# A change to a kernel

A Trainium2 kernel in raw Bass. Each change is traced through the code before it is run; then its result is given, and at the end why.

## The inputs

From the reference program:

~~~python
kernel_name = 'mk_recurrent_d1_jaxref_r8_0c49fc'
~~~

The reference program's inputs, by name, type and shape:

~~~text
L0_attn_x: float32 [2, 512, 512]
L0_attn_wq_a: float32 [192, 512]
L0_attn_q_norm_w: float32 [192]
L0_attn_wq_b: float32 [6144, 192]
L0_attn_wkv_a: float32 [128, 512]
L0_attn_kv_norm_w: float32 [64]
L0_attn_wkv_b: float32 [8192, 64]
L0_attn_wo: float32 [512, 4096]
L0_ffn_W_base: float32 [512, 512]
L0_ffn_b_base: float32 [512]
L0_ffn_W_router: float32 [8, 512]
L0_ffn_lora_A: float32 [8, 16, 512]
L0_ffn_lora_B: float32 [8, 512, 16]
~~~

## The kernel

This version passes the check below. Parts that the changes do not touch are left out, as marked.

~~~python
import concourse.bass as bass
from concourse import mybir
from contextlib import ExitStack
f32 = mybir.dt.float32
f32r = mybir.dt.float32r
f16 = mybir.dt.float16
bf16 = mybir.dt.bfloat16
u32 = mybir.dt.uint32
ALU = mybir.AluOpType
ACT = mybir.ActivationFunctionType
AX = mybir.AxisListType
P = 128
B, S, D = 2, 512, 512
NT = B * S // P
KD = D // P
NH, NOPE, ROPE, VD = 32, 128, 64, 128
QL, KL = 192, 64
NE, R = 8, 16
EPS_LN, EPS_RMS = 1e-5, 1e-6
LORA_SCALE = 32.0 / 16.0
NQ = S // P
GT = 2
HP = 2
NP = NH // HP
GP = 2
NI = NP // GP
UPI = GP * B * HP
NU = NI * UPI
SPI = UPI * NQ
NN = NU * NQ
OPI = GP * B
NO = NI * OPI
C1 = QL + KL + ROPE + NE * R + NE
cQ, cC, cK, cH, cL = 0, QL, QL + KL, QL + KL + ROPE, QL + KL + ROPE + NE * R
PS = 1024.0
MASKED = -1e37
GV = 2
LEAD, LAG = 3, 4
PIECES = 4
NB = 4
CONSTS = 8
wQ = 0
wR = wQ + HP * 256
wK = wR + 2 * HP * ROPE
WAF = wK + HP * KL
wV = 0
wO = wV + HP * KL
WMF = wO + HP * D
def fillers(it, s):
    pair, uu, qt = it * GP + s // 16, (s % 16) // 4, s % 4
    out = []
    if qt == 2 and UPI * it + s // 4 + 3 < NU:
        out.append(("q", UPI * it + s // 4 + 3))
    if uu == 0 and qt == 3 and pair + 1 < NP:
        out.append(("A", pair + 1))
    if s % 8 == 5 and OPI * it + s // 8 >= 1:
        out.append(("OT", OPI * it + s // 8 - 1))
    if s in (4, 5) and it == 0:
        out.append(("HT", s - 4))
    if s in OUT_STEPS:
        out.append(("out", NT * (it - 1) + OUT_STEPS.index(s)) if it else ("ffn", OUT_STEPS.index(s)))
    if s in M_STEPS:
        out.append(("M", GP * it + M_STEPS.index(s)))
    return out
OUT_STEPS = [7, 8, 11, 12, 15, 16, 17, 20]
M_STEPS = [24, 27]
SWAP = [i ^ 1 for i in range(32)]
START = [("A", 0), ("q", 0), ("q", 1), ("q", 2)]
DRAIN = [("out", NT * (NI - 1) + t) for t in range(NT)]
DRAIN.insert(4, ("OT", NO - 1))
RING = {}
for _item in START + [i for it in range(NI) for s in range(SPI) for i in fillers(it, s)] + DRAIN:
    RING[_item] = len(RING)
ORDER = list(RING)
DR = {_item: _n + 1 for _n, _item in enumerate(i for i in ORDER if i[0] != "q")}
RPI = sum(len(fillers(1, s)) for s in range(SPI))
DPI = RPI - UPI
def first_block(n):
    return (n % NQ) * 2 if n % 2 else 0
BLOCKS = [2 * (1 + 2), 2 * (3 + 4)]
def W(it, value, rate):
    return value if isinstance(it, int) else it * rate + (value - rate)
def attention_kernel(nc, x, w1, wb, lbt, wp, qw, kvw, bb, cosq, sinq, cosk, sink, identd, maskd,
                     iotad, out):
    ctx = ExitStack()
    with ctx:
        def sb(name, shape, dt=f32):
            return ctx.enter_context(nc.sbuf_tensor(name, shape, dt))
        def sem(name):
            return ctx.enter_context(nc.semaphore(name))
        bank = [ctx.enter_context(nc.psum_tensor(f"bank{i}", [P, 512], f32)) for i in range(8)]
        sBank, tBank, oBank, rBank = bank[0:4], bank[2:4], bank[4:6], bank[6:8]
        ident = sb("ident", [P, P])
        mask = sb("mask", [P, S], bf16)
        CQ = sb("CQ", [P, S])
        SQ = sb("SQ", [P, S])
        CK = sb("CK", [P, NQ, ROPE])
        SK = sb("SK", [P, NQ, ROPE])
# ... lines 99 to 101 left out
        kvs = sb("kvs", [P, 1])
        bbb = sb("bbb", [P, D])
        iota = sb("iota", [P, NE])
        lbT = sb("lbT", [P, D])
        kTh, kTl = sb("kTh", [P, B * S], f32r), sb("kTl", [P, B * S], f32r)
        ch, cl = sb("ch", [P, NT, KL], f16), sb("cl", [P, NT, KL], f16)
# ... lines 108 to 110 left out
        WA = [Wbuf[:, i * WAF:(i + 1) * WAF] for i in range(2)]
        WM = [Wbuf[:, 2 * WAF + i * WMF:2 * WAF + (i + 1) * WMF] for i in range(2)]
        with ExitStack() as early:
            wbh, wbl = (early.enter_context(nc.sbuf_tensor(n, [P, KD, D], f32r)) for n in ("wbh", "wbl"))
        acc = sb("acc", [P, NT, D])
        xTh, xTl = sb("xTh", [P, KD, B * S], f32r), sb("xTl", [P, KD, B * S], f32r)
        hwT = sb("hwT", [P, NT, P])
        w1raw = Wbuf[:, 0:KD * C1].rearrange("p (k c) -> p k c", k=KD)
        wbraw = Wbuf[:, KD * D:2 * KD * D].rearrange("p (k c) -> p k c", k=KD)
        QWh = [sb(f"QWh{i}", [P, 2, HP, P], f32r) for i in range(2)]
        QWl = [sb(f"QWl{i}", [P, 2, HP, P], f32r) for i in range(2)]
        q32 = [sb(f"q32_{i}", [P, S]) for i in range(2)]
        qs = [sb(f"qs{i}", [P, S]) for i in range(2)]
        PN = [sb(f"probsHL{i}", [P, BLOCKS[i % 2] * P], f16) for i in range(4)]
        PT = [sb(f"probsT{i}", [P, BLOCKS[i % 2], P], f16) for i in range(4)]
        nmax = sb("nmax", [P, 8])
        sums = sb("sums", [P, 4, NQ * HP])
        rinv = sb("rinv", [P, 2, NQ * HP])
        s_x = [sem(f"x{t}") for t in range(NT)]
        s_const, s_kconst, s_wbd = sem("constants_loaded"), sem("latent_constants_loaded"), sem("wb_loaded")
        s_w1d = [sem(f"w1_half{i}_loaded") for i in range(2)]
        s_wa = [sem(f"query_weights{i}_loaded") for i in range(2)]
# ... lines 133 to 141 left out
        s_ms = sem("mean_squares_ready")
        s_qk, s_qkh, s_qkl = sem("kcqn_psum"), sem("kcqn_high"), sem("kcqn_low")
        s_pool = sem("gpsimd_chain")
        s_ed, s_ex = sem("router_gap_ready"), sem("router_exp")
        s_hw, s_wt = sem("lora_hidden_ready"), sem("expert_weights_ready")
        s_sig, s_g = sem("sigmoid_ready"), sem("gate_ready")
        s_full, s_drained = sem("filler_psum"), sem("filler_drained")
        s_hi = sem("filler_high")
        s_wrh, s_wr = sem("rope_weights_high"), sem("rope_weights_split")
        s_sw = [sem(f"q_swapped{i}") for i in range(2)]
        s_qc, s_qv, s_qa, s_qh, s_ql = sem("q_copied"), sem("q_sin"), sem("q_roped"), sem("q_high"), sem("q_low")
        s_S, s_max, s_exp = sem("scores"), sem("row_max"), sem("row_exp")
        s_ph, s_pl = sem("probs_high"), sem("probs_low")
        s_T = [sem(f"probs_transposed{i}") for i in range(4)]
        s_PV, s_ri, s_o = sem("latent_out"), sem("row_sums_inverted"), sem("latent_out_normed")
        s_acc0 = sem("acc_zeroed")
        s_fin, s_fm, s_fx, s_xr, s_out = (sem("attn_out_final"), sem("gated"), sem("residual_added"),
                                          sem("x_reloaded"), sem("stored"))
        s_last = sem("last_tile_done")
        s_base, s_based = sem("base_psum"), sem("base_drained")
        def unit_of(n):
            return n // NQ
        start_ctx = ExitStack()
        def st(name, shape, dt=f32):
            return start_ctx.enter_context(nc.sbuf_tensor(name, shape, dt))
        w1h, w1l = st("w1h", [P, KD, C1], f32r), st("w1l", [P, KD, C1], f32r)
# ... lines 168 to 181 left out
        topi = st("topi", [P, NT, 8], u32)
        idx = st("idx", [P, NT, 2])
        gap = st("gap", [P, NT])
        eg = st("eg", [P, NT])
        p12 = st("p12", [P, 2, NT])
        oh = st("oh", [P, 2, NT, NE])
        kvw_s = st("kvw_s", [P, KL])
        hw = st("hw", [P, NT, NE * R])
        start_ctx.close()
        qh = [sb(f"qh{i}", [P, S], f32r) for i in range(4)]
        ql = [sb(f"ql{i}", [P, S], f32r) for i in range(4)]
        sig = [t[:, :] for t in q32 + qs + [CQ, SQ, bbb, lbT]]
        osb = [sb(f"osb{i}", [P, NQ, P]) for i in range(2)]
        OTh, OTl = sb("OTh", [P, GP, B * S], f32r), sb("OTl", [P, GP, B * S], f32r)
        Mh, Ml = sb("Mh", [P, GP, D], f32r), sb("Ml", [P, GP, D], f32r)
        block = ctx.enter_context(nc.Block())
        x_t = x.rearrange("b (q p) d -> p (b q) d", p=P)
        out_t = out.rearrange("b (q p) d -> p (b q) d", p=P)
        xres = [Wbuf[:, t * D:(t + 1) * D] for t in range(NT)]
        @block.sync
        def _(sp):
            def load_x(t):
                if t >= 4:
                    sp.wait_ge(s_xn, t - 3)
                sp.dma_start(xin[t % 4][:, :], x_t[:, t, :]).then_inc(s_x[t], 16)
# ... lines 207 to 215 left out
            def load(p, which, j):
                if which == "A":
                    c, n = j * WAF // PIECES, WAF // PIECES
                    sp.dma_start(WA[p % 2][:, c:c + n], wp[p, :, c:c + n]).then_inc(s_wa[p % 2], 16)
                else:
                    c, n = j * WMF // PIECES, WMF // PIECES
                    sp.dma_start(WM[p % 2][:, c:c + n], wp[p, :, WAF + c:WAF + c + n]).then_inc(s_wm[p % 2], 16)
            def load_all(p, which):
                for j in range(PIECES):
                    load(p, which, j)
            sp.wait_ge(s_w1l, 2)
            load_all(0, "A")
            for dst, src in ((CQ, cosq), (SQ, sinq), (mask, maskd), (iota, iotad), (lbT, lbt)):
                sp.dma_start(dst[:], src).then_inc(s_const, 16)
            sp.dma_start(bbb[:, :], bb.partition_broadcast(P)).then_inc(s_const, 16)
            for h in range(HP):
                sp.dma_start(kvcol[h * KL:(h + 1) * KL, :], kvw.rearrange("(c a) -> c a", a=1)).then_inc(s_const, 16)
            load_all(1, "A")
            sp.wait_ge(s_wbl, KD)
            load_all(0, "M")
            load_all(1, "M")
            sp.wait_ge(s_drained, DR["A", 0])
            sp.wait_ge(s_wr, 1)
            load_all(2, "A")
            def swap(u):
                i = u % 2
                sp.wait_ge(s_qc, u + 1)
                sp.dma_start(qs[i][KL:P:2, :], q32[i][KL + 1:P:2, :]).then_inc(s_sw[i], 16)
                sp.dma_start(qs[i][KL + 1:P:2, :], q32[i][KL:P:2, :]).then_inc(s_sw[i], 16)
            def transpose_probs(m):
                sp.wait_ge(s_pl, 2 * m + 2)
                if m >= 4:
                    sp.wait_ge(s_PV, 2 * m - 6)
                sp.dma_start_transpose(PT[m % 4][:, :, :], PN[m % 4][:, :]).then_inc(s_T[m % 4], 16)
            for n in range(NN):
                if n % 2 == 0:
                    transpose_probs(n // 2)
                for kind, p in fillers(n // SPI, n % SPI):
                    if kind == "q":
                        swap(p)
                for j in range(PIECES):
                    g = n - 3 - j
                    for kind, p in fillers(g // SPI, g % SPI) if g >= 0 else ():
                        if kind in ("A", "M") and p + 2 < NP:
                            if j == 0:
                                sp.wait_ge(s_drained, DR[kind, p])
                                if kind == "A":
                                    sp.wait_ge(s_wr, p + 1)
                            load(p + 2, kind, j)
            sp.wait_ge(s_drained, DR["M", NP - 1])
            sp.dma_start(Wbuf[:, :].rearrange("p (t d) -> p t d", t=NT), x_t).then_inc(s_xr, 16)
            for t in range(NT):
                if t < NT - 1:
                    sp.wait_ge(s_fx, t + 1)
                else:
                    sp.wait_ge(s_last, 1)
                sp.dma_start(out_t[:, t, :], acc[:, t, :]).then_inc(s_out, 16)
            sp.wait_ge(s_out, 16 * NT)
        @block.tensor
        def _(pe):
            pe.wait_ge(s_id, 16)
            three = ((0, 0), (0, 1), (1, 0))
            def x_transposes(t):
                pe.wait_ge(s_xn, t + 1)
                if t >= 2:
                    pe.wait_ge(s_xl, t - 1)
                for k in range(KD):
                    mm = pe.transpose(bank[t % 2][:, k * P:(k + 1) * P], xn[t % 2][:, k * P:(k + 1) * P], ident[:, :])
                mm.then_inc(s_xt, 1)
            def project(t):
# ... lines 286 to 289 left out
                for k in range(KD):
                    if t == 0 and k % 2 == 0:
                        pe.wait_ge(s_w1l, k // 2 + 1)
                    for a, b in three:
# ... lines 294 to 297 left out
            def key_query_transposes(t):
                if t % GT == 0:
                    g = t // GT
                    pe.wait_ge(s_kc, g + 1)
                    pe.wait_ge(s_qn, g + 1)
                    pe.wait_ge(s_qd, g + 1)
                if t >= 2:
                    pe.wait_ge(s_qkl, t - 1)
                for j, src in enumerate((kc[:, t, :], qn[:, t, 0:P], qn[:, t, P:2 * P])):
                    mm = pe.transpose(bank[4 + t % 2][:, j * P:(j + 1) * P], src, ident[:, :])
                mm.then_inc(s_qk, 1)
            def ring_slot(it, item):
                r = RING[item]
                if r >= 2:
                    kind, i = ORDER[r - 2]
                    if kind == "q":
                        pe.wait_ge(s_qc, W(it, i + 1, UPI))
                    else:
                        pe.wait_ge(s_drained, W(it, DR[kind, i], DPI))
                return rBank[r % 2]
            def absorb(it, p):
                dst = ring_slot(it, ("A", p))
                pe.wait_ge(s_wa[p % 2], W(it, 16 * PIECES * (p // 2 + 1), 16 * PIECES * GP // 2))
                w = WA[p % 2]
                for c in range(2):
                    for h in range(HP):
                        o = (c * HP + h) * KL
                        mm = pe.matmul(dst[:, o:o + KL], w[:, wQ + h * 256 + c * P:wQ + h * 256 + (c + 1) * P],
                                       w[:, wK + h * KL:wK + (h + 1) * KL], start=True, stop=True)
                mm.then_inc(s_full, 1)
            def query(it, u):
                p, b, h = u // 4, (u // 2) % 2, u % 2
                dst = ring_slot(it, ("q", u))
                if u % 4 == 0:
                    pe.wait_ge(s_drained, W(it, DR["A", p], DPI))
                    pe.wait_ge(s_wr, W(it, p + 1, GP))
                h_, l_ = QWh[p % 2], QWl[p % 2]
                cols = slice(b * S, (b + 1) * S)
                work = ((h_, 0, R1), (h_, 0, R2), (l_, 0, R1), (h_, 1, R3), (l_, 1, R3))
                for n, (w, c, r) in enumerate(work):
                    mm = pe.matmul(dst[:, :], w[:, c, h, :], r[:, cols], start=(n == 0), stop=(n == 4))
                mm.then_inc(s_full, 1)
            def merge(it, p):
                dst = ring_slot(it, ("M", p))
                pe.wait_ge(s_wm[p % 2], W(it, 16 * PIECES * (p // 2 + 1), 16 * PIECES * GP // 2))
                w = WM[p % 2]
                for h in range(HP):
                    mm = pe.matmul(dst[h * KL:(h + 1) * KL, :], w[:, wV + h * KL:wV + (h + 1) * KL],
                                   w[:, wO + h * D:wO + (h + 1) * D], start=True, stop=True)
                mm.then_inc(s_full, 1)
            def out_transposes(it, ob):
                dst = ring_slot(it, ("OT", ob))
                pe.wait_ge(s_o, W(it, ob + 1, OPI))
                for q in range(NQ):
                    mm = pe.transpose(dst[:, q * P:(q + 1) * P], osb[ob % 2][:, q, :], ident[:, :])
                mm.then_inc(s_full, 1)
            def out_project(it, ot):
                g, t = ot // NT, ot % NT
                dst = ring_slot(it, ("out", ot))
                if t % NQ == 0:
                    pe.wait_ge(s_drained, W(it, DR["OT", OPI * (g + 1) - 2 + t // NQ], DPI))
                n = 0
                for j in range(GP):
                    for a, b in three:
                        mm = pe.matmul(dst[:, :], (OTh, OTl)[a][:, j, t * P:(t + 1) * P], (Mh, Ml)[b][:, j, :],
                                       start=(n == 0), stop=(n == 3 * GP - 1))
                        n += 1
                mm.then_inc(s_full, 1)
            def lora_transposes(it, g):
                dst = ring_slot(it, ("HT", g))
                pe.wait_ge(s_hw, 1)
                for j in range(4):
                    mm = pe.transpose(dst[:, j * P:(j + 1) * P], hw[:, 4 * g + j, :], ident[:, :])
                mm.then_inc(s_full, 1)
            def base_products(dst, t, last):
                n, tok = 0, slice(t * P, (t + 1) * P)
                for k in range(KD):
                    for a, b in three:
                        mm = pe.matmul(dst[:, :], (xTh, xTl)[a][:, k, tok], (wbh, wbl)[b][:, k, :],
                                       start=(n == 0), stop=(last and n == 3 * KD - 1))
                        n += 1
                return mm
            def base(t):
                if t == 0:
                    pe.wait_ge(s_wbl, KD)
                    pe.wait_ge(s_prc, NT)
                if t >= 2:
                    pe.wait_ge(s_based, t - 1)
                base_products(tBank[t % 2], t, True).then_inc(s_base, 1)
            def linear(it, t):
                dst = ring_slot(it, ("ffn", t))
                if t == 0:
                    pe.wait_ge(s_drained, DR["HT", 1])
                if t >= NB:
                    base_products(dst, t, False)
                pe.matmul(dst[:, :], hwT[:, t, :], lbT[:, :], start=(t < NB), stop=True).then_inc(s_full, 1)
            fill = {"HT": lora_transposes, "ffn": linear, "A": absorb, "q": query, "M": merge, "OT": out_transposes, "out": out_project}
            def scores(it, n):
                u, qt = unit_of(n), n % NQ
                b = (u // 2) % 2
                if qt == 0:
                    pe.wait_ge(s_ql, W(it, u + 1, UPI))
                w = (qt + 1) * P
                dst = sBank[n % 4]
                if n >= 4:
                    pe.wait_ge(s_pl, W(it, n - 3, SPI))
                for m, (a, k) in enumerate(((qh, kTh), (qh, kTl), (ql, kTh))):
                    mm = pe.matmul(dst[:, 0:w], a[u % 4][:, qt * P:(qt + 1) * P], k[:, b * S:b * S + w],
                                   start=(m == 0), stop=(m == 2))
                mm.then_inc(s_S, 1)
            def times_latents(it, n):
                u, qt = unit_of(n), n % NQ
                b, h, ob = (u // 2) % 2, u % 2, u // 2
                pe.wait_ge(s_T[n // 2 % 4], W(it, 16 * (n // 8 + 1), 16 * SPI // 8))
                if h == 0 and qt == 0 and ob >= 2:
                    pe.wait_ge(s_o, W(it, ob - 1, OPI))
                dst = oBank[ob % 2][:, (qt * HP + h) * KL:(qt * HP + h + 1) * KL]
                m, last, src, f = 0, 3 * (qt + 1) - 1, PT[n // 2 % 4], first_block(n)
                for k in range(qt + 1):
                    for j, c in ((f + k, ch), (f + k, cl), (f + qt + 1 + k, ch)):
                        mm = pe.matmul(dst, src[:, j, :], c[:, b * NQ + k, :],
                                       start=(m == 0), stop=(m == last))
                        m += 1
                mm.then_inc(s_PV, 1)
            x_transposes(0)
            for t in range(NT):
# ... lines 424 to 434 left out
                if t == 6:
                    pe.wait_ge(s_qkl, NQ)
                    query(0, 0)
            query(0, 1)
            base(0)
            key_query_transposes(4)
# ... lines 441 to 445 left out
            def step(it, k, s):
                n = SPI * k + s
                if n + LEAD < NN:
                    scores(it, n + LEAD)
                for kind, i in fillers(k, s):
                    fill[kind](it, i)
                if n >= LAG:
                    times_latents(it, n - LAG)
            pe.wait_ge(s_xl, NT)
            pe.wait_ge(s_prc, NT)
            pe.wait_ge(s_const, 16 * CONSTS)
            pe.wait_ge(s_qkl, NT)
            scores(0, 0)
            scores(0, 1)
            query(0, 2)
            base(3)
            pe.wait_ge(s_based, NB)
            scores(0, 2)
            for s in range(SPI):
                step(0, 0, s)
            with pe.Fori(1, NI - 1) as i:
                for s in range(SPI):
                    step(i, 1, s)
            for s in range(SPI):
                step(NI - 1, NI - 1, s)
# ... lines 471 to 478 left out
        def _(act):
# ... lines 480 to 482 left out
            def high_x(t):
                act.wait_ge(s_xt, t + 1)
                act.activation(xTh[:, :, t * P:(t + 1) * P], bank[t % 2][:, :].rearrange("p (k t) -> p k t", k=KD),
                               ACT.Copy).then_inc(s_xh, 1)
            def copy_projection(t):
                act.wait_ge(s_pr, t + 1)
                act.activation(pr[:, t, :], bank[2 + t % 2][:, 0:C1], ACT.Copy).then_inc(s_prc, 1)
            def root(t):
                act.wait_ge(s_varq, t + 1)
                act.activation(rstd[:, t:t + 1], mv[:, t, 1:2], ACT.Sqrt, bias=eps[:, 0:1]).then_inc(s_sq, 1)
            def high_w1(i):
                act.wait_ge(s_w1d[i], 16)
                act.activation(w1h[:, 2 * i:2 * i + 2, :], w1raw[:, 2 * i:2 * i + 2, :], ACT.Copy).then_inc(s_w1h, 1)
            def rms_roots(g):
                act.wait_ge(s_ms, g + 1)
                act.activation(ms[:, g * GT:(g + 1) * GT, :], ms[:, g * GT:(g + 1) * GT, :], ACT.Sqrt).then_inc(s_rms, 1)
            def copies(g):
                ts = slice(g * GT, (g + 1) * GT)
                act.wait_ge(s_cf, g + 1)
                act.activation(ch[:, ts, :], cf[:, ts, :], ACT.Copy).then_inc(s_ch, 1)
                act.wait_ge(s_qn, g + 1)
                act.activation(qn[:, ts, QL:256], qn[:, ts, P:QL], ACT.Copy).then_inc(s_qd, 1)
            def high_kq(t):
                act.wait_ge(s_qk, t + 1)
                src = bank[4 + t % 2]
                for j, dst in enumerate((kTh, R1, R3)):
                    c = act.activation(dst[:, t * P:(t + 1) * P], src[:, j * P:(j + 1) * P], ACT.Copy)
                c.then_inc(s_qkh, 1)
            def high(it, item):
                kind, i = item
                r = RING[item]
                src = rBank[r % 2]
                if kind == "A":
                    act.wait_ge(s_full, W(it, r + 1, RPI))
                    act.activation(QWh[i % 2][:, :, :, 0:KL], src[:, 0:4 * KL].rearrange("p (c h k) -> p c h k", c=2, h=2),
                                   ACT.Copy).then_inc(s_hi, 1)
                if kind == "q":
                    act.wait_ge(s_full, W(it, r + 1, RPI))
                    if i >= 2:
                        act.wait_ge(s_ql, W(it, i - 1, UPI))
                    act.activation(q32[i % 2][:, :], src[:, :], ACT.Copy).then_inc(s_qc, 1)
                if kind == "M":
                    act.wait_ge(s_full, W(it, r + 1, RPI))
                    act.activation(Mh[:, i % GP, :], src[:, :], ACT.Identity, scale=kvs[:, 0:1]).then_inc(s_hi, 1)
                if kind == "OT":
                    act.wait_ge(s_full, W(it, r + 1, RPI))
                    act.activation(OTh[:, (i // B) % GP, (i % B) * S:(i % B + 1) * S], src[:, :], ACT.Copy).then_inc(s_hi, 1)
            def high_rope_weights(it, p):
                act.wait_ge(s_wa[p % 2], W(it, 16 * PIECES * (p // 2 + 1), 16 * PIECES * GP // 2))
                if p >= 2:
                    act.wait_ge(s_full, W(it, RING["q", 4 * p - 5] + 1, RPI))
                act.activation(QWh[p % 2][:, :, :, KL:P],
                               WA[p % 2][:, wR:wR + 4 * ROPE].rearrange("p (c h k) -> p c h k", c=2, h=2),
                               ACT.Copy).then_inc(s_wrh, 1)
            def high_query(it, u):
                act.wait_ge(s_qa, W(it, u + 1, UPI))
                if u >= 4:
                    act.wait_ge(s_S, W(it, NQ * (u - 3), SPI))
                act.activation(qh[u % 4][:, :], q32[u % 2][:, :], ACT.Copy).then_inc(s_qh, 1)
            def exps(it, n):
                u, qt = unit_of(n), n % NQ
                w = (qt + 1) * P
                act.wait_ge(s_max, W(it, n + 1, SPI))
                act.activation(sBank[n % 4][:, 0:w], sBank[n % 4][:, 0:w], ACT.Exp, bias=nmax[:, n % 8:n % 8 + 1],
                               scale=-1.0, accum_out=sums[:, (u // 2) % 4, qt * HP + u % 2:qt * HP + u % 2 + 1])\
                   .then_inc(s_exp, 1)
            def high_probs(it, n):
                w = (n % NQ + 1) * P
                f = first_block(n) * P
                act.wait_ge(s_exp, W(it, n + 1, SPI))
                if n >= 8:
                    act.wait_ge(s_T[n // 2 % 4], W(it, 16 * (n // 8), 16 * SPI // 8))
                act.activation(PN[n // 2 % 4][:, f:f + w], sBank[n % 4][:, 0:w], ACT.Copy, scale=PS).then_inc(s_ph, 1)
            def high_wb(i):
                act.activation(wbh[:, 2 * i:2 * i + 2, :], wbraw[:, 2 * i:2 * i + 2, :], ACT.Copy).then_inc(s_wbh, 1)
            act.wait_ge(s_eps, 1)
            act.activation(early_root[:, :], eps[:, :], ACT.Sqrt)
# ... lines 560 to 593 left out
            def step(it, k, s):
                n = SPI * k + s
                if n + 2 < NN:
                    exps(it, n + 2)
                for kind, i in fillers(k, s):
                    if kind == "A":
                        high_rope_weights(it, i)
                for item in fillers(k, s - 1) if s else ():
                    if item[0] != "q":
                        high(it, item)
                if n + 1 < NN:
                    high_probs(it, n + 1)
                for item in fillers(k, s):
                    if item[0] == "q":
                        high(it, item)
                if s % 4 == 3 and UPI * k + s // 4 + 2 < NU:
                    high_query(it, UPI * k + s // 4 + 2)
            exps(0, 0)
            exps(0, 1)
            high_probs(0, 0)
            for s in range(SPI):
                step(0, 0, s)
            with act.Fori(1, NI - 1) as i:
                for s in range(SPI):
                    step(i, 1, s)
            def sigmoid(t):
                act.activation(sig[t], gate[:, t, :], ACT.Sigmoid).then_inc(s_sig, 1)
            for s in range(SPI):
                step(NI - 1, NI - 1, s)
                if s >= SPI - 2:
                    for t in range(NT)[2 * (s - SPI + 2):(2 if s < SPI - 1 else NT)]:
                        sigmoid(t)
            high(0, ("OT", NO - 1))
        @block.gpsimd
        def _(pool):
            chain = [0]
            def link(ins):
                chain[0] += 1
                ins.then_inc(s_pool, 1)
                pool.wait_ge(s_pool, chain[0])
            def rope_weights(it, p):
                pool.wait_ge(s_wrh, W(it, p + 1, GP))
                raw = WA[p % 2][:, wR:wR + 4 * ROPE].rearrange("p (c h k) -> p c h k", c=2, h=2)
                hi, lo = QWh[p % 2][:, :, :, KL:P], QWl[p % 2][:, :, :, KL:P]
                pool.tensor_tensor(lo, raw, hi.bitcast(f32), ALU.subtract).then_inc(s_wr, 1)
            def rope(it, u):
                i = u % 2
                pool.wait_ge(s_ql, W(it, u, UPI))
                if u % 4 == 3 and u // 4 + 1 < NP:
                    pool.wait_ge(s_wr, W(it, (u + 1) // 4 + 1, GP))
                pool.wait_ge(s_sw[i], W(it, 32 * ((u - 3) // 2 + 1), 32 * UPI // 2))
                pool.tensor_tensor(q32[i][KL:P, :], q32[i][KL:P, :], CQ[KL:P, :], ALU.mult)
                pool.tensor_tensor(qs[i][KL:P, :], qs[i][KL:P, :], SQ[KL:P, :], ALU.mult).then_inc(s_qv, 1)
                pool.wait_ge(s_qv, W(it, u + 1, UPI))
                pool.tensor_tensor(q32[i][KL:P, :], q32[i][KL:P, :], qs[i][KL:P, :], ALU.add).then_inc(s_qa, 1)
                low_query(it, u)
            def keys(g):
                ts, qs_ = slice(g * GT, (g + 1) * GT), slice(g * GT % NQ, g * GT % NQ + GT)
                pool.wait_ge(s_prc, (g + 1) * GT)
                xk = pr[:, ts, cK:cK + ROPE]
# ... lines 654 to 658 left out
                link(pool.tensor_tensor(te[:, :, :, 1], xe[:, :, :, 0], se[:, :, :, 1], ALU.mult))
                pool.tensor_tensor(kc[:, ts, KL:], kc[:, ts, KL:], t2[:, ts, :], ALU.add)
                pool.wait_ge(s_cf, g + 1)
                pool.tensor_tensor(kc[:, ts, 0:KL], cf[:, ts, :], kvw_s[:, :].unsqueeze(1).to_broadcast([P, GT, KL]),
                                   ALU.mult).then_inc(s_kc, 1)
                pool.wait_ge(s_ch, g + 1)
                link(pool.tensor_tensor(cl[:, ts, :], cf[:, ts, :], ch[:, ts, :], ALU.subtract))
            def low_query(it, u):
                pool.wait_ge(s_qh, W(it, u + 1, UPI))
                pool.tensor_tensor(ql[u % 4][:, :], q32[u % 2][:, :], qh[u % 4][:, :].bitcast(f32), ALU.subtract)\
                    .then_inc(s_ql, 1)
            def finish_rope(u):
                i = u % 2
                if u == 1:
                    pool.wait_ge(s_ql, 1)
                if u == 2:
                    pool.wait_ge(s_hw, 1)
                pool.wait_ge(s_qc, u + 1)
                pool.tensor_tensor(qs[i][KL:P, :], qs[i][KL:P, :], SQ[KL:P, :], ALU.mult).then_inc(s_qv, 1)
                pool.wait_ge(s_qv, u + 1)
                pool.tensor_tensor(q32[i][KL:P, :], q32[i][KL:P, :], qs[i][KL:P, :], ALU.add).then_inc(s_qa, 1)
                pool.wait_ge(s_qa, u + 1)
            pool.memset(eps[:, :], EPS_LN).then_inc(s_eps, 1)
            pool.wait_ge(s_kconst, 16 * 4)
            link(pool.tensor_scalar(kvw_s[:, :], kvwb[:, :], -float(NOPE + ROPE) ** -0.5, 1.0, ALU.mult, ALU.mult))
            for t in range(NT - 1):
                if t in (0, 1, 3, 5):
                    k = (0, 1, 3, 5).index(t)
                    pool.wait_ge(s_wbh, k // 2 + 1)
                    pool.tensor_tensor(wbl[:, k, :], wbraw[:, k, :], wbh[:, k, :].bitcast(f32), ALU.subtract)\
                        .then_inc(s_wbl, 1)
                if t in (2, 4, 6):
                    keys(t // 2 - 1)
                if t == 4:
                    rope_weights(0, 0)
            finish_rope(0)
            keys(3)
            low_query(0, 0)
            finish_rope(1)
            low_query(0, 1)
            pool.wait_ge(s_wt, 1)
            pool.tensor_tensor(hw[:, :, :].rearrange("p t (e r) -> p (t e) r", e=NE),
                               pr[:, :, cH:cH + NE * R].rearrange("p t (e r) -> p t e r", e=NE),
                               oh[:, 0, :, :].unsqueeze(3).to_broadcast([P, NT, NE, R]), ALU.mult).then_inc(s_hw, 1)
            finish_rope(2)
            low_query(0, 2)
            def step(it, k, s):
                for kind, i in fillers(k, s):
                    if kind == "A":
                        rope_weights(it, i)
                for kind, i in fillers(k, s - 1) if s else ():
                    if kind == "q":
                        rope(it, i)
            for s in range(SPI):
                step(0, 0, s)
            with pool.Fori(1, NI - 1) as i:
                for s in range(SPI):
                    step(i, 1, s)
            for s in range(SPI):
                step(NI - 1, NI - 1, s)
            for t in range(NT - GV):
                pool.wait_ge(s_sig, t + 1)
                pool.tensor_tensor(gate[:, t, :], gate[:, t, :], sig[t], ALU.mult).then_inc(s_g, 1)
            pool.wait_ge(s_xr, 16)
            for t in range(NT - 1):
# ... lines 724 to 726 left out
        def _(dve):
            chain = [0]
            def link(ins):
                chain[0] += 1
                ins.then_inc(s_dv, 1)
                dve.wait_ge(s_dv, chain[0])
            def variance(t):
                dve.wait_ge(s_x[t], 16)
                link(dve.bn_stats(stats[:, t, :], xin[t % 4][:, :]))
                dve.bn_aggr(mv[:, t, :], stats[:, t, :]).then_inc(s_varq, 1)
            def normalise(t):
                dve.wait_ge(s_sq, t + 1)
                link(dve.reciprocal(rstd[:, t:t + 1], rstd[:, t:t + 1]))
                if t >= 2:
                    dve.wait_ge(s_xt, t - 1)
                dve.tensor_scalar(xn[t % 2][:, :], xin[t % 4][:, :], mv[:, t, 0:1], rstd[:, t:t + 1],
                                  ALU.subtract, ALU.mult).then_inc(s_xn, 1)
            def low_x(t):
                dve.wait_ge(s_xh, t + 1)
                tok = slice(t * P, (t + 1) * P)
                dve.tensor_tensor(xTl[:, :, tok], bank[t % 2][:, :].rearrange("p (k t) -> p k t", k=KD),
                                  xTh[:, :, tok].bitcast(f32), ALU.subtract).then_inc(s_xl, 1)
            def squares(t):
                dve.wait_ge(s_prc, t + 1)
                dve.tensor_tensor_reduce(qn[:, t, 0:QL], pr[:, t, cQ:cQ + QL], pr[:, t, cQ:cQ + QL], 1.0 / QL, EPS_RMS,
                                         ALU.mult, ALU.add, ms[:, t, 0:1])
                ins = dve.tensor_tensor_reduce(cf[:, t, :], pr[:, t, cC:cC + KL], pr[:, t, cC:cC + KL], 1.0 / KL, EPS_RMS,
                                               ALU.mult, ALU.add, ms[:, t, 1:2])
                if t % GT == GT - 1:
                    ins.then_inc(s_ms, 1)
            def latents(g):
                ts = slice(g * GT, (g + 1) * GT)
                dve.wait_ge(s_rms, g + 1)
                link(dve.reciprocal(ms[:, ts, :], ms[:, ts, :]))
                for t in range(g * GT, (g + 1) * GT):
                    ins = dve.tensor_scalar(cf[:, t, :], pr[:, t, cC:cC + KL], ms[:, t, 1:2], None, ALU.mult)
                ins.then_inc(s_cf, 1)
                for t in range(g * GT, (g + 1) * GT):
                    ins = dve.scalar_tensor_tensor(out=qn[:, t, 0:QL], in0=pr[:, t, cQ:cQ + QL], scalar=ms[:, t, 0:1],
                                                   in1=qwb[:, :], op0=ALU.mult, op1=ALU.mult)
                ins.then_inc(s_qn, 1)
            def low_w1(i):
                dve.wait_ge(s_w1h, i + 1)
                dve.tensor_tensor(w1l[:, 2 * i:2 * i + 2, :], w1raw[:, 2 * i:2 * i + 2, :],
                                  w1h[:, 2 * i:2 * i + 2, :].bitcast(f32), ALU.subtract).then_inc(s_w1l, 1)
            def low_kq(t):
                dve.wait_ge(s_qkh, t + 1)
                src = bank[4 + t % 2]
                c = slice(t * P, (t + 1) * P)
                dve.tensor_tensor(kTl[:, c], src[:, 0:P], kTh[:, c].bitcast(f32), ALU.subtract)
                dve.tensor_tensor(R2[:, c], src[:, P:2 * P], R1[:, c].bitcast(f32), ALU.subtract)
                dve.tensor_tensor(R3[KL:P, c], src[KL:P, 2 * P:3 * P], R3[KL:P, c].bitcast(f32), ALU.subtract)\
                   .then_inc(s_qkl, 1)
            def drain(it, item):
                kind, i = item
                r = RING[item]
                src = rBank[r % 2]
                if kind == "A":
                    dve.wait_ge(s_hi, W(it, HI[item] + 1, HPI))
                    dst = QWh[i % 2][:, :, :, 0:KL]
                    dve.tensor_tensor(QWl[i % 2][:, :, :, 0:KL], src[:, 0:4 * KL].rearrange("p (c h k) -> p c h k", c=2, h=2),
                                      dst.bitcast(f32), ALU.subtract).then_inc(s_drained, 1)
                if kind == "M":
                    dve.wait_ge(s_hi, W(it, HI[item] + 1, HPI))
                    dve.scalar_tensor_tensor(out=Ml[:, i % GP, :], in0=src[:, :], scalar=kvs[:, 0:1],
                                             in1=Mh[:, i % GP, :].bitcast(f32), op0=ALU.mult, op1=ALU.subtract)\
                       .then_inc(s_drained, 1)
                if kind == "OT":
                    dve.wait_ge(s_hi, W(it, HI[item] + 1, HPI))
                    j, c = (i // B) % GP, slice((i % B) * S, (i % B + 1) * S)
                    dve.tensor_tensor(OTl[:, j, c], src[:, :], OTh[:, j, c].bitcast(f32), ALU.subtract)\
                       .then_inc(s_drained, 1)
                if kind == "HT":
                    dve.wait_ge(s_full, r + 1)
                    dve.tensor_copy(hwT[:, 4 * i:4 * i + 4, :], src[:, :].rearrange("p (t c) -> p t c", t=4))\
                       .then_inc(s_drained, 1)
                if kind == "ffn":
                    dve.wait_ge(s_full, r + 1)
                    dve.tensor_tensor(gate[:, i, :], src[:, :], gate[:, i, :] if i < NB else bbb[:, :], ALU.add)\
                       .then_inc(s_drained, 1)
                if kind == "out":
                    t = i % NT
                    dve.wait_ge(s_full, W(it, r + 1, RPI))
                    if i < NT:
                        dve.wait_ge(s_acc0, NT)
                    dve.tensor_tensor(acc[:, t, :], acc[:, t, :], src[:, :], ALU.add).then_inc(s_drained, 1)
            def first_rope(u):
                i, src = u % 2, rBank[RING["q", u] % 2]
                dve.wait_ge(s_full, RING["q", u] + 1)
                if u >= 2:
                    dve.wait_ge(s_ql, u - 1)
                dve.stream_shuffle(qs[i][KL:P, :], src[KL:P, :], SWAP)
                dve.tensor_tensor(q32[i][:, :], src[:, :], CQ[:, :], ALU.mult).then_inc(s_qc, 1)
            def drain_base(t):
                dve.wait_ge(s_base, t + 1)
                dve.tensor_tensor(gate[:, t, :], tBank[t % 2][:, :], bbb[:, :], ALU.add).then_inc(s_based, 1)
            variance(0)
            variance(1)
            normalise(0)
            normalise(1)
# ... lines 827 to 830 left out
            for t in range(NT):
# ... lines 832 to 846 left out
                if t == 4:
                    drain(0, START[0])
                if t == 6:
                    dve.wait_ge(s_const, 16 * CONSTS)
                    first_rope(0)
            latents(3)
            low_kq(4)
            low_kq(5)
            dve.tensor_tensor(gap[:, :], top[:, :, 1], top[:, :, 0], ALU.subtract).then_inc(s_ed, 1)
            for t in range(NT):
                ins = dve.max_index(topi[:, t, :], top[:, t, :], pr[:, t, cL:cL + NE])
            link(ins)
            first_rope(1)
            drain_base(0)
            low_kq(6)
# ... lines 862 to 877 left out
            def row_max(it, n):
                w = (n % NQ + 1) * P
                dve.wait_ge(s_S, W(it, n + 1, SPI))
                dve.tensor_tensor_reduce(sBank[n % 4][:, 0:w], sBank[n % 4][:, 0:w], mask[:, S - w:S], 1.0, -MASKED,
                                         ALU.add, ALU.min, nmax[:, n % 8:n % 8 + 1]).then_inc(s_max, 1)
            def low_probs(it, n):
                w = (n % NQ + 1) * P
                dve.wait_ge(s_ph, W(it, n + 1, SPI))
                dst, f = PN[n // 2 % 4], first_block(n) * P
                dve.scalar_tensor_tensor(out=dst[:, f + w:f + 2 * w], in0=sBank[n % 4][:, 0:w], scalar=PS,
                                         in1=dst[:, f:f + w], op0=ALU.mult, op1=ALU.subtract).then_inc(s_pl, 1)
            def normalise_block(it, ob):
                dve.wait_ge(s_PV, W(it, NQ * HP * (ob + 1), SPI))
                dve.reciprocal(rinv[:, ob % 2, :], sums[:, ob % 4, :]).then_inc(s_ri, 1)
                dve.wait_ge(s_ri, W(it, ob + 1, OPI))
                dve.tensor_tensor(osb[ob % 2][:, :, :].rearrange("p q (h c) -> p (q h) c", h=HP),
                                  oBank[ob % 2][:, :].rearrange("p (m c) -> p m c", c=KL),
                                  rinv[:, ob % 2, :].unsqueeze(2).to_broadcast([P, NQ * HP, KL]), ALU.mult)\
                   .then_inc(s_o, 1)
            def step(it, k, s):
                n = SPI * k + s
                if n + LEAD < NN:
                    row_max(it, n + LEAD)
                if s % 8 == 4 and n > 8:
                    normalise_block(it, OPI * k + s // 8 - 1)
                for item in fillers(k, s - 1) if s else ():
                    drain(it, item)
                if n + 1 < NN:
                    low_probs(it, n + 1)
            row_max(0, 0)
            row_max(0, 1)
            drain_base(2)
            first_rope(2)
            drain_base(3)
            row_max(0, 2)
            low_probs(0, 0)
            for s in range(SPI):
                step(0, 0, s)
                if s >= SPI - NT:
                    dve.memset(acc[:, s - SPI + NT, :], 0.0).then_inc(s_acc0, 1)
            for k in range(1, NI):
                for s in range(SPI):
                    step(k, k, s)
            def apply_gate(t):
                dve.wait_ge(s_drained, DR["out", NT * (NI - 1) + t])
                if t < NT - GV:
                    dve.wait_ge(s_g, t + 1)
                dve.tensor_tensor(acc[:, t, :], acc[:, t, :], gate[:, t, :], ALU.mult).then_inc(s_fm, 1)
            for j, item in enumerate(DRAIN):
# ... lines 927 to 929 left out
                if j == 1:
                    for t in range(NT - GV, NT):
                        dve.wait_ge(s_sig, t + 1)
                        ins = dve.tensor_tensor(gate[:, t, :], gate[:, t, :], sig[t], ALU.mult)
                    link(ins)
                if j in (1, 2, 3) or j > 5:
                    apply_gate(j - 1 if j < 4 else j - 2)
                if j == 4:
                    apply_gate(3)
# ... lines 939 to 942 left out
HI = {}
for _item in RING:
    if _item[0] in ("A", "M", "OT"):
        HI[_item] = len(HI)
HPI = 2 * GP + OPI
_OUTS = [((B, S, D), "float32")]
def _tables():
# ... lines 950 to 961 left out
    return cosq, sinq, cosk, sink, np.eye(P, dtype=np.float32), mask, np.tile(np.arange(NE, dtype=np.float32), (P, 1))
def kernel(**inputs):
# ... lines 964 to 968 left out
    def by_rows(w):
        return w.reshape(KD, P, -1).transpose(1, 0, 2)
    w1 = by_rows(np.concatenate([a["wq_a"].T, a["wkv_a"].T, a["lora_A"].reshape(NE * R, D).T, a["W_router"].T], axis=1))
    wb = by_rows(a["W_base"].T)
    lbt = a["lora_B"].transpose(0, 2, 1).reshape(NE * R, D)
    wqb = a["wq_b"].reshape(NP, HP, NOPE + ROPE, QL)
    nope = wqb[:, :, :NOPE, :].transpose(0, 2, 1, 3)
    nope = np.concatenate([nope, nope[..., P:QL]], axis=-1).reshape(NP, P, HP * 256)
    rope = wqb[:, :, NOPE:, :].transpose(0, 3, 1, 2)
    rope = np.stack([rope[:, 0:P], np.concatenate([rope[:, P:QL], rope[:, P:QL]], axis=1)], axis=2)
    rope = rope.reshape(NP, P, 2 * HP * ROPE)
    wkv = a["wkv_b"].reshape(NP, HP, 2, P, KL).transpose(0, 3, 2, 1, 4).reshape(NP, P, 2 * HP * KL)
    wo = a["wo"].T.reshape(NP, HP, VD, D).transpose(0, 2, 1, 3).reshape(NP, P, HP * D)
# ... lines 982 to 989 left out
    for name, v in zip(names, arrays_in):
        v = np.ascontiguousarray(v)
        arrays[f"in_{name}"] = v
        args.append(nc.dram_tensor(f"in_{name}", v.shape, mybir.dt.from_np(v.dtype), kind="ExternalInput").ap())
    args.append(nc.dram_tensor("out_0", _OUTS[0][0], f32, kind="ExternalOutput").ap())
# ... lines 995 to 998 left out
~~~

## The check

Each version is built for the chip and then run in the instruction-level simulator with its race detector on. The run must end, and the outputs must be finite and agree with the reference within bounds. A version can fail by a data race, a semaphore race, a deadlock, NaN or inf, wrong values, a read of memory that it has not written, or a refusal by the build. The simulator fills memory that was never written with NaN and refuses most reads of bytes that still belong to an earlier tile. The race detector takes semaphore waits and drains, with what follows from them, as order. Queue order serves between TensorE's matmuls and transposes, except in the row-tile case below; on another engine it does not order a compute instruction's write after an earlier compute instruction's read, whatever the distance. It also counts as data races, when nothing orders them, two engines on one PSUM bank and 32-partition quadrant, reads included; two matmuls from different row tiles of one tiling mode into one bank and quadrant; and two Pool instructions in which different Q7 cores both read or both write the same 16 partitions, the cores being counted from each operand's start partition. A wait on an engine's compute instruction covers its earlier compute instructions. Most reads of SBUF or PSUM bytes last written under another tensor's name are refused, padding included.

## Change 1, to the kernel above

~~~diff
--- before.py
+++ after.py
@@ -49,23 +49,27 @@
 def fillers(it, s):
     pair, uu, qt = it * GP + s // 16, (s % 16) // 4, s % 4
     out = []
-    if qt == 2 and UPI * it + s // 4 + 3 < NU:
-        out.append(("q", UPI * it + s // 4 + 3))
-    if uu == 0 and qt == 3 and pair + 1 < NP:
+    if uu == 0 and qt == 0 and pair + 1 < NP:
         out.append(("A", pair + 1))
+    if qt == 3 and UPI * it + s // 4 + AHEAD < NU:
+        out.append(("q", UPI * it + s // 4 + AHEAD))
     if s % 8 == 5 and OPI * it + s // 8 >= 1:
         out.append(("OT", OPI * it + s // 8 - 1))
-    if s in (4, 5) and it == 0:
-        out.append(("HT", s - 4))
-    if s in OUT_STEPS:
-        out.append(("out", NT * (it - 1) + OUT_STEPS.index(s)) if it else ("ffn", OUT_STEPS.index(s)))
+    if s in (4, 6) and it == 0:
+        out.append(("HT", s // 2 - 2))
+    if s in FFN_STEPS and it == 0:
+        out.append(("ffn", FFN_STEPS.index(s)))
+    if s in OUT_STEPS and it:
+        out.append(("out", NT * (it - 1) + OUT_STEPS.index(s)))
     if s in M_STEPS:
         out.append(("M", GP * it + M_STEPS.index(s)))
     return out
-OUT_STEPS = [7, 8, 11, 12, 15, 16, 17, 20]
-M_STEPS = [24, 27]
+AHEAD = 4
+FFN_STEPS = [8, 9, 10, 12, 14, 17, 18, 20]
+OUT_STEPS = [1, 4, 8, 10, 12, 14, 18, 20]
+M_STEPS = [24, 26]
 SWAP = [i ^ 1 for i in range(32)]
-START = [("A", 0), ("q", 0), ("q", 1), ("q", 2)]
+START = [("A", 0), ("q", 0), ("q", 1), ("q", 2), ("q", 3)]
 DRAIN = [("out", NT * (NI - 1) + t) for t in range(NT)]
 DRAIN.insert(4, ("OT", NO - 1))
 RING = {}
@@ -119,8 +123,6 @@
         wbraw = Wbuf[:, KD * D:2 * KD * D].rearrange("p (k c) -> p k c", k=KD)
         QWh = [sb(f"QWh{i}", [P, 2, HP, P], f32r) for i in range(2)]
         QWl = [sb(f"QWl{i}", [P, 2, HP, P], f32r) for i in range(2)]
-        q32 = [sb(f"q32_{i}", [P, S]) for i in range(2)]
-        qs = [sb(f"qs{i}", [P, S]) for i in range(2)]
         PN = [sb(f"probsHL{i}", [P, BLOCKS[i % 2] * P], f16) for i in range(4)]
         PT = [sb(f"probsT{i}", [P, BLOCKS[i % 2], P], f16) for i in range(4)]
         nmax = sb("nmax", [P, 8])
@@ -148,7 +150,7 @@
         s_full, s_drained = sem("filler_psum"), sem("filler_drained")
         s_hi = sem("filler_high")
         s_wrh, s_wr = sem("rope_weights_high"), sem("rope_weights_split")
-        s_sw = [sem(f"q_swapped{i}") for i in range(2)]
+        s_sw = [sem(f"q_swapped{i}") for i in range(AHEAD)]
         s_qc, s_qv, s_qa, s_qh, s_ql = sem("q_copied"), sem("q_sin"), sem("q_roped"), sem("q_high"), sem("q_low")
         s_S, s_max, s_exp = sem("scores"), sem("row_max"), sem("row_exp")
         s_ph, s_pl = sem("probs_high"), sem("probs_low")
@@ -188,9 +190,11 @@
         kvw_s = st("kvw_s", [P, KL])
         hw = st("hw", [P, NT, NE * R])
         start_ctx.close()
+        q32 = [sb(f"q32_{i}", [P, S]) for i in range(AHEAD)]
+        qs = [sb(f"qs{i}", [P, S]) for i in range(AHEAD)]
         qh = [sb(f"qh{i}", [P, S], f32r) for i in range(4)]
         ql = [sb(f"ql{i}", [P, S], f32r) for i in range(4)]
-        sig = [t[:, :] for t in q32 + qs + [CQ, SQ, bbb, lbT]]
+        sig = [t[:, :] for t in q32 + qs]
         osb = [sb(f"osb{i}", [P, NQ, P]) for i in range(2)]
         OTh, OTl = sb("OTh", [P, GP, B * S], f32r), sb("OTl", [P, GP, B * S], f32r)
         Mh, Ml = sb("Mh", [P, GP, D], f32r), sb("Ml", [P, GP, D], f32r)
@@ -238,7 +242,7 @@
             sp.wait_ge(s_wr, 1)
             load_all(2, "A")
             def swap(u):
-                i = u % 2
+                i = u % AHEAD
                 sp.wait_ge(s_qc, u + 1)
                 sp.dma_start(qs[i][KL:P:2, :], q32[i][KL + 1:P:2, :]).then_inc(s_sw[i], 16)
                 sp.dma_start(qs[i][KL + 1:P:2, :], q32[i][KL:P:2, :]).then_inc(s_sw[i], 16)
@@ -458,6 +462,7 @@
             scores(0, 0)
             scores(0, 1)
             query(0, 2)
+            query(0, 3)
             base(3)
             pe.wait_ge(s_based, NB)
             scores(0, 2)
@@ -518,9 +523,9 @@
                                    ACT.Copy).then_inc(s_hi, 1)
                 if kind == "q":
                     act.wait_ge(s_full, W(it, r + 1, RPI))
-                    if i >= 2:
-                        act.wait_ge(s_ql, W(it, i - 1, UPI))
-                    act.activation(q32[i % 2][:, :], src[:, :], ACT.Copy).then_inc(s_qc, 1)
+                    if i >= AHEAD:
+                        act.wait_ge(s_ql, W(it, i - AHEAD + 1, UPI))
+                    act.activation(q32[i % AHEAD][:, :], src[:, :], ACT.Copy).then_inc(s_qc, 1)
                 if kind == "M":
                     act.wait_ge(s_full, W(it, r + 1, RPI))
                     act.activation(Mh[:, i % GP, :], src[:, :], ACT.Identity, scale=kvs[:, 0:1]).then_inc(s_hi, 1)
@@ -538,7 +543,7 @@
                 act.wait_ge(s_qa, W(it, u + 1, UPI))
                 if u >= 4:
                     act.wait_ge(s_S, W(it, NQ * (u - 3), SPI))
-                act.activation(qh[u % 4][:, :], q32[u % 2][:, :], ACT.Copy).then_inc(s_qh, 1)
+                act.activation(qh[u % 4][:, :], q32[u % AHEAD][:, :], ACT.Copy).then_inc(s_qh, 1)
             def exps(it, n):
                 u, qt = unit_of(n), n % NQ
                 w = (qt + 1) * P
@@ -606,7 +611,7 @@
                 for item in fillers(k, s):
                     if item[0] == "q":
                         high(it, item)
-                if s % 4 == 3 and UPI * k + s // 4 + 2 < NU:
+                if s % 4 == 1 and UPI * k + s // 4 + 2 < NU:
                     high_query(it, UPI * k + s // 4 + 2)
             exps(0, 0)
             exps(0, 1)
@@ -637,11 +642,11 @@
                 hi, lo = QWh[p % 2][:, :, :, KL:P], QWl[p % 2][:, :, :, KL:P]
                 pool.tensor_tensor(lo, raw, hi.bitcast(f32), ALU.subtract).then_inc(s_wr, 1)
             def rope(it, u):
-                i = u % 2
+                i = u % AHEAD
                 pool.wait_ge(s_ql, W(it, u, UPI))
                 if u % 4 == 3 and u // 4 + 1 < NP:
                     pool.wait_ge(s_wr, W(it, (u + 1) // 4 + 1, GP))
-                pool.wait_ge(s_sw[i], W(it, 32 * ((u - 3) // 2 + 1), 32 * UPI // 2))
+                pool.wait_ge(s_sw[i], W(it, 32 * (u // AHEAD), 32 * UPI // AHEAD))
                 pool.tensor_tensor(q32[i][KL:P, :], q32[i][KL:P, :], CQ[KL:P, :], ALU.mult)
                 pool.tensor_tensor(qs[i][KL:P, :], qs[i][KL:P, :], SQ[KL:P, :], ALU.mult).then_inc(s_qv, 1)
                 pool.wait_ge(s_qv, W(it, u + 1, UPI))
@@ -665,10 +670,10 @@
                 link(pool.tensor_tensor(cl[:, ts, :], cf[:, ts, :], ch[:, ts, :], ALU.subtract))
             def low_query(it, u):
                 pool.wait_ge(s_qh, W(it, u + 1, UPI))
-                pool.tensor_tensor(ql[u % 4][:, :], q32[u % 2][:, :], qh[u % 4][:, :].bitcast(f32), ALU.subtract)\
+                pool.tensor_tensor(ql[u % 4][:, :], q32[u % AHEAD][:, :], qh[u % 4][:, :].bitcast(f32), ALU.subtract)\
                     .then_inc(s_ql, 1)
             def finish_rope(u):
-                i = u % 2
+                i = u % AHEAD
                 if u == 1:
                     pool.wait_ge(s_ql, 1)
                 if u == 2:
@@ -701,11 +706,13 @@
                                pr[:, :, cH:cH + NE * R].rearrange("p t (e r) -> p t e r", e=NE),
                                oh[:, 0, :, :].unsqueeze(3).to_broadcast([P, NT, NE, R]), ALU.mult).then_inc(s_hw, 1)
             finish_rope(2)
-            low_query(0, 2)
+            finish_rope(3)
             def step(it, k, s):
                 for kind, i in fillers(k, s):
                     if kind == "A":
                         rope_weights(it, i)
+                if k == 0 and s in (1, 4):
+                    low_query(it, 2 + s // 4)
                 for kind, i in fillers(k, s - 1) if s else ():
                     if kind == "q":
                         rope(it, i)
@@ -811,10 +818,8 @@
                         dve.wait_ge(s_acc0, NT)
                     dve.tensor_tensor(acc[:, t, :], acc[:, t, :], src[:, :], ALU.add).then_inc(s_drained, 1)
             def first_rope(u):
-                i, src = u % 2, rBank[RING["q", u] % 2]
+                i, src = u % AHEAD, rBank[RING["q", u] % 2]
                 dve.wait_ge(s_full, RING["q", u] + 1)
-                if u >= 2:
-                    dve.wait_ge(s_ql, u - 1)
                 dve.stream_shuffle(qs[i][KL:P, :], src[KL:P, :], SWAP)
                 dve.tensor_tensor(q32[i][:, :], src[:, :], CQ[:, :], ALU.mult).then_inc(s_qc, 1)
             def drain_base(t):
@@ -908,6 +913,7 @@
             row_max(0, 1)
             drain_base(2)
             first_rope(2)
+            first_rope(3)
             drain_base(3)
             row_max(0, 2)
             low_probs(0, 0)
~~~

### Trace

1. Hunks, in order.
- `fillers`, `AHEAD`, `FFN_STEPS`, `OUT_STEPS`, `M_STEPS`, `START`: "A" moves to steps 0 and 16, "q" to steps with `s % 4 == 3` and unit `+ AHEAD`. HT, ffn, out and M move too, and `RING`, `ORDER`, `DR`, `HI` follow.
- `q32`, `qs`: from two each before `start_ctx` to four each after its close. `sig` is those eight tiles.
- `s_sw`: four semaphores.
- `swap`, `high`, `high_query`, `rope`, `low_query`, `finish_rope`, `first_rope`: index `% AHEAD`.
- PE: `query(0, 3)` added.
- ACT: `high` waits `s_ql` at `i - AHEAD + 1`; `high_query` moves to `s % 4 == 1`.
- Pool: `rope` waits `32 * (u // AHEAD)`. `finish_rope(3)` replaces `low_query(0, 2)`; `low_query` 2 and 3 move to steps 1 and 4.
- DVE: `first_rope(3)` added, its `s_ql` wait removed.

2. Units per iteration. NU = 64, UPI = 8, SPI = 32. In it = 0 the q steps are 3, 7, 11, 15, 19, 23, 27, 31, for units 4 to 11. In it = 1 they are 12 to 19. In it = 7 only units below 64 qualify: 60 to 63, at steps 3 to 15. START gives 0 to 3, so every unit enters the ring once.

3. Ring counts. One middle iteration holds 8 q, 2 A, 4 OT, 8 out and 2 M, so RPI = 24 and DPI = 16. HPI = 2*2 + 4 = 8 matches A, M and OT. For it = 0, 8 q, 2 A, 3 OT, 2 HT, 8 ffn and 2 M make 25. RPI, and DPI through it, is computed from the same lists, and the loop's strides agree with them.

4. Weight order at the new "A" steps. Does `high_rope_weights(2)` overwrite `QWh[0]` while a query reads it? It waits for `RING["q", 3] + 1` on `s_full`, and unit 3 is the last user of pair 0. For q4 at PE step 3, A1 is queued at PE step 0, copied by ACT and drained by DVE at step 1. Rope weights for A1 are split by Pool at step 0. This closes.

5. `rope`'s semaphores. Unit 4 uses `s_sw[0]`, target 32*1, after one swap of two 16-count DMAs. Unit 8 wants 64. In the loop the stride is `32 * UPI // AHEAD` = 64, two swaps per slot per iteration. Reuse of slot 0 by unit 8 waits for `s_ql` >= 5, which follows unit 4's last reader. A later swap into one slot follows that copy, so two units' swaps do not mix their counts.

6. Start of the steady part. `low_query(0, 2)` at Pool step 1 waits for `s_qh` >= 3 from ACT step 1. `low_query(0, 3)` at Pool step 4 waits for ACT step 5, `high_query(3)`. `rope(4)` then needs `s_ql` >= 4. PE's `scores(12)`, at step 9, also wants 4. ACT step 5 needs `exps(7)`, thus scores 7 from PE step 4. No cycle arises here.

7. Does each unit's q get roped? Pool's step reads `for kind, i in fillers(k, s - 1) if s else ():` and calls `rope` for q items. It handles items of steps 0 to 30 only, and nothing at s = 0 looks back at step 31 of the preceding iteration. Before the change the last q step was 30, handled at s = 31. Now unit 11 sits at step 31 of it = 0.

8. Follow unit 11. PE runs `query(0, 11)`. ACT copies it within step 31, because its q loop uses `fillers(k, s)`. SP's `swap(11)` runs at n = 31. Pool's step 31 handles `fillers(0, 30)`, which holds no q. `Fori` starts with s = 0, which handles `()`. Pool has then called `low_query` for units 0 to 10 only, so `s_ql` can reach 11 and `s_qa` 11.

9. In it = 1, Pool s = 4 handles step 3, unit 12: `pool.wait_ge(s_ql, W(it, u, UPI))` wants 12. Only `low_query` increments `s_ql`, and Pool itself issues it, so this wait can never be met. ACT stops too: `high_query` at s = 5 of it = 1 has unit 11 and waits for `s_qa` >= 12. PE's `scores(44)`, the first of unit 11, waits for `s_ql` >= 12. The hang is certain on any schedule that gets there.

10. Moved memory. `start_ctx` is closed before `q32` is made, and the allocations nest, so `q32` begins where `w1h` began. `w1h` is 4*456*4 = 7296 bytes, so `w1h` and `w1l` cover 0 to 14591. `q32[0]` covers 0 to 2047 and `qs[0]` covers 8192 to 10239. `first_rope(0)` writes both in DVE's t = 6 trip, after `s_full` reaches 2. Does a later `project(7)` still read `w1h`? The PE lines that place `project` in the loop are left out, as is part of `project`. If it runs in trip 7, its reads meet bytes written under `q32` or race with them. The printed lines do not settle that.

11. More of the same region. `qh` now starts at 16384 and `ql` at 24576, over tiles whose declarations are left out. `ql[0]` and `ql[1]` are written before Pool reads `pr` for `hw`, and where `pr` lies is not printed. This also stays open. Total space cannot be formed.

12. DVE's removed wait in `first_rope`. Unit 2 used to reuse slot 0; with four slots it has its own, and nothing of an earlier unit is there. `first_rope(3)` reads the bank of ring 4 after `s_full` 5, and `query(0, 3)` waits for unit 1's `s_qc` through `ring_slot`. `sig` over `q32` and `qs` would be used only at the end, past the hang.

13. Weighing. The certain fault is the dropped `rope(11)`: Pool waits for ever for a twelfth `s_ql`. The move of `q32` and `qs` over `w1h` could fail earlier, as a race or a read of another tensor's bytes, but depends on left-out lines. The forecast is a hang in the first trip of the loop.

Verdict before the run: it deadlocks (chance of passing: 2 in 100).

### Result

The version read memory that it had not written, or went out of bounds.

~~~text
RuntimeError: Attempt to read data for sbuf tensor w1l (id: 50) accessed memory that's potentially conflicting with
  - qs0 (line 92, 
~~~

## Trying a fix

Step 10 found it: `qs0` lies on bytes of `w1l`, id 50; the message is cut at line 92. Slots 0 and 1 belong outside the start region; slots 2 and 3 need start readers finished. Step 9's missing `rope(11)` is mended too.

~~~diff
--- before.py
+++ after.py
@@ -124,4 +124,6 @@
         QWh = [sb(f"QWh{i}", [P, 2, HP, P], f32r) for i in range(2)]
         QWl = [sb(f"QWl{i}", [P, 2, HP, P], f32r) for i in range(2)]
+        q32 = [sb(f"q32_{i}", [P, S]) for i in range(2)]
+        qs = [sb(f"qs{i}", [P, S]) for i in range(2)]
         PN = [sb(f"probsHL{i}", [P, BLOCKS[i % 2] * P], f16) for i in range(4)]
         PT = [sb(f"probsT{i}", [P, BLOCKS[i % 2], P], f16) for i in range(4)]
@@ -191,8 +193,8 @@
         hw = st("hw", [P, NT, NE * R])
         start_ctx.close()
-        q32 = [sb(f"q32_{i}", [P, S]) for i in range(AHEAD)]
-        qs = [sb(f"qs{i}", [P, S]) for i in range(AHEAD)]
         qh = [sb(f"qh{i}", [P, S], f32r) for i in range(4)]
         ql = [sb(f"ql{i}", [P, S], f32r) for i in range(4)]
+        q32 += [sb(f"q32_{i}", [P, S]) for i in range(2, AHEAD)]
+        qs += [sb(f"qs{i}", [P, S]) for i in range(2, AHEAD)]
         sig = [t[:, :] for t in q32 + qs]
         osb = [sb(f"osb{i}", [P, NQ, P]) for i in range(2)]
@@ -714,5 +716,5 @@
                 if k == 0 and s in (1, 4):
                     low_query(it, 2 + s // 4)
-                for kind, i in fillers(k, s - 1) if s else ():
+                for kind, i in fillers(k, s - 1) if s or k else ():
                     if kind == "q":
                         rope(it, i)
@@ -913,4 +915,5 @@
             row_max(0, 1)
             drain_base(2)
+            dve.wait_ge(s_hw, 1)
             first_rope(2)
             first_rope(3)
~~~

Slots 0 and 1 leave `w1h` and `w1l`; `qh` and `ql` regain their places. Slots 2 and 3 start at byte 16384 of the start region, and `s_hw` holds their first writes behind Pool's read of `pr`. The total of the tiles that outlive `start_ctx` stays that of change 1. `fillers(1, -1)` gives unit 11, whose targets 64 on `s_sw[3]` and 4 on `s_wr` are met. The main risk is `hw`, likely beyond byte 24576, or another live start tile under the new slots. Chance of passing: 74 in 100.

The patched version passed the check.

The pass shows that the reported fault is gone once slots 0 and 1 lie outside the start region, and that unit 11 is now roped (simulator only; the patched version was not run on a chip). The patch cures both faults and keeps four slots. `dve.wait_ge(s_hw, 1)` gives up overlap of `first_rope(2)` with Pool's chain. Its need rests on left-out places of start tiles, guessed at in the try, and no run tested it alone. Declaring slots 2 and 3 after `Mh, Ml` is another place; it would move `osb` and the tiles after it down over start tiles whose places are not printed, so their first writes would need the same check.

## Why change 1 failed

By the check's rule, most reads of bytes last written under another name are refused, the read of `w1l` here among them. Before the change the slots that `first_rope` writes early were declared ahead of `start_ctx`'s tiles. A chip would be harmed by a late projection's read: it would take query data for weights (not run). The second rule: a consumer one step behind must also look back across the iteration's edge, which a last q step of 30 had made needless.

The trace in hindsight. Step 10 had the exact overlap, yet ended "The printed lines do not settle that", and step 13 ranked the hang first. Where `project` sits is indeed not printed. What could be seen is that `first_rope(0)` lies inside `for t in range(NT)` at t = 6. The printed waits before `query(0, 0)`, `pe.wait_ge(s_qkl, NQ)` among them, do not cover a projection queued after it, while the old declarations kept exactly these early-written tiles outside the start region. The step looked for the position of the late read and not for a wait that would protect the moved tiles. A fault at start-up also comes before one in the first `Fori` trip.

The hang of steps 7 to 9 stands by the code but was not reached. The patched version does not have it: its Pool step takes `fillers(k, s - 1) if s or k else ()`, and `fillers(1, -1)` yields unit 11. The recounts of steps 2, 3 and 5 hold.

To carry over. When tiles move behind the close of a start-up allocation scope, compute which closed tiles they overlay, and for each first write find the wait that covers the old tile's last reader; rank such a start-up fault ahead of one in the main loop.
